# A change to a kernel

A Trainium2 kernel in raw Bass. Each change is traced through the code before it is run; then its result is given, and at the end why.

## The inputs

From the reference program:

~~~python
kernel_name = 'mk_early_fusion_embed_d1_tok_img768_r4_4c2aba'
~~~

The reference program's inputs, by name, type and shape:

~~~text
x: float32 [16, 3, 112, 112]
x_txt: int32 [16, 128]
L0_tok_W: float32 [192, 768]
L0_tok_b: float32 [192]
L0_txt_color_W: float32 [4, 64]
L0_txt_shape_W: float32 [4, 64]
L0_txt_quantity_W: float32 [4, 64]
L0_txt_special_W: float32 [6, 192]
L0_attn_w_qkv: float32 [576, 192]
L0_attn_w_out: float32 [192, 192]
L0_attn_b_out: float32 [192]
L0_ffn_w1: float32 [192, 96]
L0_ffn_b1: float32 [96]
L0_ffn_w2: float32 [96, 8]
L0_ffn_b2: float32 [8]
L0_ffn_down_w: float32 [8, 192, 256]
L0_ffn_down_b: float32 [8, 256]
L0_ffn_up_w: float32 [8, 256, 192]
L0_ffn_gamma: float32 [192]
L0_ffn_beta: float32 [192]
~~~

## The kernel

This version passes the check below. Parts that the changes do not touch are left out, as marked.

~~~python
from contextlib import ExitStack
import numpy as np
import concourse.bass as bass
from concourse import mybir
F32 = mybir.dt.float32
BF16 = mybir.dt.bfloat16
I32 = mybir.dt.int32
ALU = mybir.AluOpType
ACT = mybir.ActivationFunctionType
AX_X = mybir.AxisListType.X
B = 16
NI, NT = 49, 128
N = NI + NT
T = B * N
C = 192
CP = C // 2
H, D = 12, 16
# ... lines 18 to 21 left out
E, ED = 8, 256
LN_EPS = 1e-5
GATE_EPS = 1e-8
BLK = 472
NBLK = T // BLK
TT = 118
SUB = BLK // TT
TPAD = T + 16
QW = 192
REST = N - 128
PW = 64 + REST
UNITS = 3
PAIRS = H // 2
NPAIR = B * PAIRS
PER = 2 * PAIRS
# ... lines 37 to 45 left out
def wait(eng, sem, value):
    if not (isinstance(value, int) and value <= 0):
        eng.wait_ge(sem, value)
# ... lines 49 to 55 left out
def build(nc, a, out):
    with ExitStack() as ctx:
        def sb(name, shape, dt=F32):
            return ctx.enter_context(nc.sbuf_tensor(name, shape, dt))
        def sem(name):
            return ctx.enter_context(nc.semaphore(name))
        bank = [ctx.enter_context(nc.psum_tensor(f"bank{i}", [128, 512], F32)) for i in range(8)]
        parts_dram = nc.dram_tensor("qk_parts", (3, 2 * C, TPAD), BF16).ap()
        hT = sb("hT", [CP, 2, T])
        hn = sb("hn", [CP, 2, TPAD])
        w_tok = sb("w_tok", [128, KP, C])
        b_tok = sb("b_tok", [CP, 2])
# ... lines 68 to 76 stand in the diff
        w_o = sb("w_o", [128, GROUPS, C])
        b_o = sb("b_o", [CP, 2])
        ident = sb("ident", [128, 128])
# ... lines 80 to 87 stand in the diff
        b2 = sb("b2", [TT, E])
        earlier = sb("earlier", [TT, E, E])
        down_b = sb("down_b", [128, 2 * E])
        gamma = sb("gamma", [TT, C])
        beta = sb("beta", [TT, C])
# ... lines 93 to 99 stand in the diff
            v = area[0:shape[0], at:at + words]
            if dt is not F32:
                v = v.bitcast(dt)
            names = ["x", "y", "z"][:len(shape) - 1]
            if len(names) > 1:
                v = v.rearrange(f"p ({' '.join(names)}) -> p {' '.join(names)}",
                                **dict(zip(names[1:], shape[2:])))
            return v, at + words
# ... lines 108 to 111 left out
        for u in range(2):
            q_st[u], o = carve(area_a, o, [128, H, QW], BF16)
            k_st[u], o = carve(area_a, o, [128, H, N], BF16)
        part, o = [None] * 2, 0
        rest = [None] * 2
        for u in range(2):
            part[u], o = carve(area_b, o, [128, 9, BLK], BF16)
# ... lines 119 to 139 stand in the diff
        neg_max = [sb(f"neg_max{u}", [128, UNITS]) for u in range(2)]
        e1 = [sb(f"e1_{u}", [128, UNITS, N]) for u in range(2)]
        sum1 = [sb(f"sum1_{u}", [128, UNITS]) for u in range(2)]
        rsum1 = [sb(f"rsum1_{u}", [128, UNITS]) for u in range(2)]
        att = [sb(f"att{u}", [128, ATW]) for u in range(2)]
# ... lines 145 to 156 stand in the diff
        rank = sb("rank", [TT, NTILE, E])
        shifted = sb("shifted", [TT, NTILE, E])
        expl = sb("expl", [TT, NTILE, E])
        kept = sb("kept", [TT, NTILE, E])
        sum_k = sb("sum_k", [TT, NTILE])
        sum_e = sb("sum_e", [TT, NTILE])
        gate = sb("gate", [TT, NTILE, E])
        gate_b = sb("gate_b", [TT, SUB, E])
        stats = sb("stats", [TT, SUB, 6])
        mv = sb("mv", [TT, SUB, 2])
        rstd_y = sb("rstd_y", [TT, SUB])
        vy = sb("vy", [TT, SUB])
        patch_in, text_in, const_in = sem("patch_in"), sem("text_in"), sem("const_in")
        expert_w_in = sem("expert_w_in")
# ... lines 171 to 178 stand in the diff
        hnb_in = [sem(f"hnb_in{u}") for u in range(2)]
# ... lines 180 to 191 stand in the diff
        IMG_BLKS, IMG_N = 2, NPATCH // 2
        TXT_BLKS, TXT_B = 4, 4
        def batches_before(tokens):
            return -(-tokens // N)
        def blk(t, n, width=BLK):
            return t[:, :, bass.ds(n * BLK, width)]
        CONSTS = 25
        @block.sync
        def _(sp):
            def load(dst, src, s):
                sp.dma_start(dst, src).then_inc(s, 16)
            load(w_tok[:], a["w_tok"], patch_in)
            load(b_tok[:], a["b_tok"], patch_in)
            for k in range(KP):
                load(x_patch[:, k, :], a["x_patch"][:, k, :], patch_in)
            load(tok_i, a["tokens"].partition_broadcast(VOC), text_in)
            for i in range(4):
                load(table[16 * i:16 * i + 16, 0:64], a["color"][i, :].partition_broadcast(16), text_in)
            for i in range(16):
                load(table[4 * i:4 * i + 4, 64:128], a["shape"][i % 4, :].partition_broadcast(4), text_in)
                load(table[4 * i:4 * i + 4, 128:C], a["quantity"], text_in)
# ... lines 213 to 222 stand in the diff
            load(gamma[:], a["gamma"].partition_broadcast(TT), const_in)
            load(beta[:], a["beta"].partition_broadcast(TT), const_in)
            sp.wait_ge(preset, 1)
            for t in range(9):
                load(parts_dram[t // 3, 128 * (t % 3):128 * (t % 3) + 128, T:TPAD], zero[:], pad_stored)
            for n in range(NBLK):
                sp.wait_ge(part_c, 3 * n + 3)
# ... lines 230 to 232 left out
            sp.wait_ge(hn_done, NBLK)
            for u in range(2):
                sp.wait_ge(parts_stored[u], 48 * NBLK // 2)
            sp.wait_ge(pad_stored, 16 * 9)
            sp.wait_ge(embed_txt, 2 * TXT_BLKS)
            sp.wait_ge(embed_img, 2 * IMG_BLKS)
            def loads(it, first, last):
                for u in range(2):
                    tok = it * (2 * N) + u * N
                    wait(sp, v_mm, 2 * it + u - 1)
                    wait(sp, s_mm, PER * it + PAIRS * (u - 1))
                    load(hn_b[u][:], hn[:, :, bass.ds(tok, QW)], hnb_in[u])
                    for s in range(8):
                        rows = slice(16 * s, 16 * s + 16)
                        load(q_st[u][rows], parts_dram[Q_PART[s], 0:C, bass.ds(tok, QW)]
                             .rearrange("(h d) n -> d h n", d=D), stack_in[u])
                        load(k_st[u][rows], parts_dram[K_PART[s], C:2 * C, bass.ds(tok, N)]
                             .rearrange("(h d) n -> d h n", d=D), stack_in[u])
                if first:
# ... lines 252 to 273 stand in the diff
            mm, tp = nc.tensor.matmul, nc.tensor.transpose
            pe.wait_ge(patch_in, 16 * (2 + KP))
            for i in range(IMG_BLKS):
                for m in range(2):
                    for k in range(KP):
                        last = mm(bank[2 * i + m][0:CP, 0:IMG_N], w_tok[:, k, CP * m:CP * m + CP],
                                  x_patch[:, k, IMG_N * i:IMG_N * (i + 1)], start=(k == 0), stop=(k == KP - 1))
                    last.then_inc(embed_mm, 1)
            pe.wait_ge(text_in, 16 * (1 + 4 + 32 + 3))
            pe.wait_ge(onehot_done, 1)
            for i in range(TXT_BLKS):
                for m in range(2):
# ... lines 286 to 288 left out
                    mm(bank[4 + q % 3][0:CP, 0:512], table[:, CP * m:CP * m + CP],
                       onehot[:, 512 * i:512 * i + 512], start=True, stop=True).then_inc(embed_mm, 1)
            def norm(base, n):
                for u in range(2):
                    if base:
                        pe.wait_ge(h_added, batches_before((n + u + 1) * BLK))
# ... lines 295 to 311 stand in the diff
                    pe.wait_ge(hn_done, n + u + 1)
                    for t in range(3):
                        q = 3 * (n + u) + t
                        if q >= 3:
                            pe.wait_ge(rest_a, q - 2)
                        for c in range(2):
                            last = mm(bank[4 + t][:, 0:BLK], w_qk[:, c, 128 * t:128 * t + 128],
                                      hn[:, c, (n + u) * BLK:(n + u + 1) * BLK], start=(c == 0), stop=(c == 1))
                        last.then_inc(qk_mm, 1)
            def attention(it, first, last_it):
                def live(k, unit=1):
                    return (not first or k >= 0) and (not last_it or k < PER // unit)
                def scores(k):
# ... lines 325 to 327 left out
                    wait(pe, exp1_a, PER * it + k - 1)
# ... lines 329 to 333 left out
                    wait(pe, exp1_b, PER * it + k)
                    for e in range(2):
                        last = mm(bank[2][64 * e:64 * e + 64, 0:N], q_st[u][:, h + e, 128:QW],
                                  k_st[u][:, h + e, :], start=True, stop=True)
                    last.then_inc(s_mm, 1)
                def transposes(k):
                    pe.wait_ge(att_done, PER * it + k + 1)
                    wait(pe, exp2_done, PER * it + k)
# ... lines 342 to 348 left out
                    tp(bank[4][:, 0:128], t[:, 128:256], ident[:]).then_inc(tr_mm, 1)
                def values(k):
                    h, u, j = 2 * (k % PAIRS), k // PAIRS % 2, 2 * (k % 2)
                    pe.wait_ge(exp2_done, PER * it + k + 1)
                    if k % 2 == 0:
                        wait(pe, o_out, PER // 2 * it + k // 2)
                    if k % PAIRS == 0:
                        pe.wait_ge(v_out, 2 * it + k // PAIRS + 1)
                    lo, hi = p_lo[k % 2], p_hi[k % 2]
                    o = bank[5][32 * j:32 * j + 32, :]
                    mm(o[:, 0:N], v_lo[u][:, h, :], lo[:, 0:N], start=True, stop=False)
                    mm(o[:, 0:N], v_hi[u][0:REST, h // 2, :], hi[0:REST, 0:N], start=False, stop=True)
                    o = bank[5][32 * j + 32:32 * j + 64, :]
                    for dst, at in ((slice(0, 128), 128 + PW), (slice(128, N), 192)):
                        w = dst.stop - dst.start
                        mm(o[:, dst], v_lo[u][:, h + 1, :], lo[:, at:at + w], start=True, stop=False)
                        last = mm(o[:, dst], v_hi[u][64:PW, h // 2, :], hi[64:PW, dst],
                                  start=False, stop=True)
# ... lines 367 to 374 stand in the diff
                    wait(pe, h_added, 2 * it + b - 2)
                    halves = w_v[:, :, :].rearrange("p c (i e d) -> p c e i d", e=2, d=D)
                    for c in range(2):
                        mm(bank[7][:, 0:C], hn_b[u][:, c, 0:128], w_v[:, c, :], start=(c == 0), stop=(c == 1))
                    for e in range(2):
                        for c in range(2):
                            last = mm(bank[7][64 * e:64 * e + 64, C:C + CP], hn_b[u][:, c, 128:QW],
                                      halves[:, c, e], start=(c == 0), stop=(c == 1))
                    last.then_inc(v_mm, 1)
                def out_proj(b):
                    pe.wait_ge(onorm_done, PER // 2 * it + GROUPS * b + GROUPS)
                    pe.wait_ge(v_out, 2 * it + (min(b + 3, 2) if last_it else b + 3))
                    wait(pe, h_added, 2 * it + b)
                    for m in range(2):
                        for g in range(GROUPS):
                            last = mm(bank[7][0:CP, N * m:N * m + N], w_o[:, g, CP * m:CP * m + CP],
                                      o_norm[b % 2][:, g, :], start=(g == 0), stop=(g == GROUPS - 1))
                    last.then_inc(proj_mm, 1)
                for s in pair_steps(first, last_it):
                    if first and s == -2:
                        v_proj(0)
                    if live(s + 2):
                        scores(s + 2)
                    if live(s):
                        transposes(s)
                    if live(s - 1):
# ... lines 401 to 406 stand in the diff
                        out_proj((s - 10) // PAIRS)
            looped(pe, attention)
            for n in range(0, NBLK, 2):
                norm(NBLK, n)
                for u in range(2):
                    pe.wait_ge(hn_done, NBLK + n + u + 1)
                    for c in range(2):
                        last = mm(bank[4 + u][0:CP, 0:BLK], w1[:, c, :], hn[:, c, (n + u) * BLK:(n + u + 1) * BLK],
                                  start=(c == 0), stop=(c == 1))
                    last.then_inc(g1_mm, 1)
                for u in range(2):
                    pe.wait_ge(g1_done, n + u + 1)
                    wait(pe, logit_done, n + u)
                    for s in range(SUB):
                        last = mm(bank[6][0:TT, E * s:E * s + E], g1[u][:, TT * s:TT * s + TT], w2[:],
                                  start=True, stop=True)
                    last.then_inc(logit_mm, 1)
            pe.wait_ge(expert_w_in, 32)
            pe.wait_ge(logit_done, NBLK)
            def experts(i, first):
                def down(e):
                    for half in range(2):
                        q = 2 * e + half
                        if not (first and q < 4):
                            pe.wait_ge(z_done, 2 * E * i + q - 3)
                        for c in range(2):
                            last = mm(bank[q % 4][:, 0:BLK], w_down[:, c, ED * e + 128 * half:][:, 0:128],
                                      hn[:, c, bass.ds(i * BLK, BLK)], start=(c == 0), stop=(c == 1))
# ... lines 435 to 443 stand in the diff
                        for half in range(2):
                            last = mm(bank[4 + 2 * (e % 2) + s // 2][0:TT, C * (s % 2):C * (s % 2) + C],
                                      z[e % 2][:, half, TT * s:TT * s + TT], w_up[:, 2 * e + half, :],
# ... lines 447 to 460 stand in the diff
                    up(e)
            experts(0, True)
            with pe.Fori(1, NBLK, 1) as i:
                experts(i, False)
        @block.scalar
        def _(act):
            fn = nc.scalar.activation
            act.wait_ge(patch_in, 16 * (2 + KP))
            for i in range(IMG_BLKS):
                for m in range(2):
                    act.wait_ge(embed_mm, 2 * i + m + 1)
                    dst = hT[:, m, i * 8 * N:(i + 1) * 8 * N].rearrange("p (b n) -> p b n", n=N)[:, :, 0:NI]
# ... lines 473 to 485 stand in the diff
                    if n >= 2:
                        act.wait_ge(parts_stored[u], 24 * n)
                    for t in range(3):
                        q = 3 * (n + u) + t
                        act.wait_ge(qk_mm, q + 1)
                        fn(part[u][:, t, :], bank[4 + t][:, 0:BLK], ACT.Copy,
                           scale=qk_scale[:, t:t + 1]).then_inc(part_a, 1)
                        act.wait_ge(rest_a, q + 1)
                        fn(part[u][:, 3 + t, :], rest[u][:, t, :], ACT.Copy).then_inc(part_b, 1)
            def attention(it, first, last_it):
                def live(k, unit=1):
                    return (not first or k >= 0) and (not last_it or k < PER // unit)
                def exp1(k):
                    act.wait_ge(max_done, PER * it + k + 1)
                    src = [bank[k % 2][:, 0:N], bank[k % 2][:, N:2 * N], bank[2][:, 0:N]]
                    for w in (2, 0, 1):
                        ins = fn(e1[k % 2][:, w, :], src[w], ACT.Exp, bias=neg_max[k % 2][:, w:w + 1],
                                 accum_out=sum1[k % 2][:, w:w + 1])
                        if w == 2:
                            ins.then_inc(exp1_b, 1)
                    ins.then_inc(exp1_a, 1)
                def exp2(k):
                    act.wait_ge(tr_mm, PER * it + k + 1)
                    wait(act, pv_mm, PER * it + k - 1)
                    fn(p_lo[k % 2][:], bank[3][:, 0:T0W], ACT.Exp)
                    fn(p_hi[k % 2][:], bank[4][:, 0:N], ACT.Exp).then_inc(exp2_done, 1)
                def out_raw(g):
# ... lines 513 to 522 stand in the diff
                    fn(v_hi[b % 2][:, :, 0:D], bank[7][:, C:C + CP].rearrange("p (h d) -> p h d", d=D),
                       ACT.Copy).then_inc(v_out, 1)
                for s in pair_steps(first, last_it):
                    if first and s == -1:
# ... lines 527 to 534 stand in the diff
                        exp2(s - 1)
# ... lines 536 to 541 stand in the diff
                    act.wait_ge(g1_mm, n + u + 1)
                    fn(g1[u][:], bank[4 + u][0:CP, 0:BLK], ACT.Gelu, bias=b1[:]).then_inc(g1_done, 1)
            act.wait_ge(route_dve, 1)
            fn(expl[:], shifted[:], ACT.Exp).then_inc(route_exp, 1)
            def experts(i, first):
                for e in range(E):
                    for half in range(2):
                        act.wait_ge(down_mm, 2 * E * i + 2 * e + half + 1)
                        if half == 0 and not (first and e < 2):
# ... lines 551 to 562 stand in the diff
        @block.vector
# ... lines 564 to 573 stand in the diff
                .then_inc(onehot_done, 1)
            for i in range(TXT_BLKS):
                for m in range(2):
                    q = 2 * i + m
                    dve.wait_ge(embed_mm, 2 * IMG_BLKS + q + 1)
                    dst = hT[:, m, i * TXT_B * N:(i + 1) * TXT_B * N].rearrange("p (b n) -> p b n", n=N)[:, :, NI:N]
                    v.scalar_tensor_tensor(
# ... lines 581 to 599 stand in the diff
                for t in range(3):
                    dve.wait_ge(part_a, 3 * n + t + 1)
                    if n >= 2 and t == 0:
                        dve.wait_ge(part_c, 3 * (n - 1))
                    v.scalar_tensor_tensor(
# ... lines 605 to 611 stand in the diff
                def live(k, unit=1):
                    return (not first or k >= 0) and (not last_it or k < PER // unit)
                def maxima(k):
                    dve.wait_ge(s_mm, PER * it + k + 1)
# ... lines 616 to 619 left out
                def normalise(k):
                    dve.wait_ge(exp1_a, PER * it + k + 1)
                    v.reciprocal(rsum1[k % 2][:], sum1[k % 2][:]).then_inc(rsum_done, 1)
                    wait(dve, tr_mm, PER * it + k - 1)
                    dve.wait_ge(rsum_done, PER * it + k + 1)
                    for w, (at, mask) in enumerate(((0, mask_a), (AT1, mask_r), (AT2, mask_b))):
                        ins = v.scalar_tensor_tensor(
# ... lines 627 to 636 stand in the diff
                        h = hT[:, m, bass.ds(it * (2 * N) + b * N, N)]
                        ins = v.scalar_tensor_tensor(out=h, in0=bank[7][0:CP, N * m:N * m + N],
                                                     scalar=b_o[:, m:m + 1], in1=h, op0=ALU.add, op1=ALU.add)
                    ins.then_inc(h_added, 1)
# ... lines 641 to 646 stand in the diff
                        normalise(s)
                    if (s - 11) % PAIRS == 0 and live((s - 11) // PAIRS, PAIRS):
                        add_out((s - 11) // PAIRS)
            looped(dve, attention)
            def logits(n):
                dve.wait_ge(logit_mm, n + 1)
# ... lines 653 to 663 stand in the diff
            of_e = logit[:].unsqueeze(3).to_broadcast([TT, NTILE, E, E])
            of_j = logit[:].unsqueeze(2).to_broadcast([TT, NTILE, E, E])
            flat = [TT, NTILE, E * E]
# ... lines 667 to 670 left out
            v.tensor_tensor(shifted[:], logit[:], top[:].unsqueeze(2).to_broadcast([TT, NTILE, E]),
                            ALU.subtract).then_inc(route_dve, 1)
# ... lines 673 to 675 left out
            v.tensor_tensor(ge, ge, tri, ALU.mult).then_inc(fin_dve, 1)
# ... lines 677 to 679 left out
            v.tensor_reduce(rank[:], cmp_gt[:], AX_X, ALU.add).then_inc(fin_dve, 1)
            dve.wait_ge(fin_dve, 6)
            dve.wait_ge(route_exp, 1)
            v.scalar_tensor_tensor(out=kept[:].rearrange("p t e -> p (t e)"), in0=rank[:].rearrange("p t e -> p (t e)"),
                                   scalar=1.5, in1=expl[:].rearrange("p t e -> p (t e)"),
                                   op0=ALU.is_lt, op1=ALU.mult).then_inc(fin_dve, 1)
            v.tensor_reduce(sum_e[:], expl[:], AX_X, ALU.add).then_inc(fin_dve, 1)
            dve.wait_ge(fin_dve, 7)
            v.tensor_reduce(sum_k[:], kept[:], AX_X, ALU.add).then_inc(fin_dve, 1)
            dve.wait_ge(fin_dve, 9)
            v.scalar_tensor_tensor(out=sum_k[:], in0=sum_e[:], scalar=GATE_EPS, in1=sum_k[:],
                                   op0=ALU.mult, op1=ALU.add).then_inc(fin_dve, 1)
            dve.wait_ge(fin_dve, 10)
            v.reciprocal(sum_e[:], sum_k[:]).then_inc(fin_dve, 1)
            dve.wait_ge(fin_dve, 11)
            v.tensor_tensor(gate[:], kept[:], sum_e[:].unsqueeze(2).to_broadcast([TT, NTILE, E]),
                            ALU.mult).then_inc(fin_dve, 1)
# ... lines 697 to 716 stand in the diff
                    ins = v.bn_stats(stats[:, s, :], acc[:, s, :])
                ins.then_inc(fin_dve, 1)
                dve.wait_ge(fin_dve, 13 + 3 * i)
                dve.sem_inc(stats_seen, 1)
                for s in range(SUB):
                    ins = v.bn_aggr(mv[:, s, :], stats[:, s, :])
                ins.then_inc(mv_done, 1)
                dve.wait_ge(rstdy_done, i + 1)
                dve.wait_ge(mv_done, i + 1)
                for s in range(SUB):
                    ins = v.tensor_scalar(acc[:, s, :], acc[:, s, :], mv[:, s, 0:1], rstd_y[:, s:s + 1],
                                          ALU.subtract, ALU.mult)
                ins.then_inc(fin_dve, 1)
                dve.wait_ge(fin_dve, 14 + 3 * i)
# ... lines 731 to 739 stand in the diff
        @block.gpsimd
        def _(pool):
# ... lines 742 to 751 stand in the diff
                    for t in range(3):
                        pool.wait_ge(part_b, 3 * (n + u) + t + 1)
                        g.tensor_tensor(part[u][:, 6 + t, :], rest[u][:, t, :], part[u][:, 3 + t, :],
# ... lines 755 to 772 stand in the diff
                g.tensor_tensor(rstd_y[:], vy[:], neg_half[0:TT, :].to_broadcast([TT, SUB]), ALU.pow)\
                    .then_inc(rstdy_done, 1)
            experts(0, True)
            with pool.Fori(1, NBLK, 1) as i:
                experts(i, False)
def constants():
    f = np.float32
    q = np.arange(128)
    k = np.arange(N)
    def mask(rows):
        return np.where((rows % NUM)[:, None] == (k % NUM)[None, :], f(0.5), f(1.0)).astype(f)
    pos = np.arange(NT, dtype=f)[:, None]
    inv = np.exp(-(np.arange(0, C, 2, dtype=f) / f(C)) * f(np.log(10000.0))).astype(f)
    ang = (pos * inv).astype(f)
    pe = np.stack([np.sin(ang), np.cos(ang)], axis=-1).reshape(NT, C).astype(f)
    scale = np.where(np.arange(2 * C) < C, f(D) ** f(-0.5), f(1.0)).astype(f)
    e = np.arange(E)
# ... lines 790 to 797 stand in the diff
        "ident": np.eye(128, dtype=f),
# ... lines 799 to 805 stand in the diff
    import concourse.bacc as bacc
    from concourse.bass_utils import run_bass_kernel_spmd
    i = {k: np.asarray(v) for k, v in inputs.items()}
    def chunks(w):
        return w.reshape(2, CP, -1).transpose(1, 0, 2)
    w_o = np.zeros((4, 32, GROUPS, C), np.float32)
    w_o[:, :D] = i["L0_attn_w_out"].T.reshape(GROUPS, 4, D, C).transpose(1, 2, 0, 3)
# ... lines 813 to 837 left out
~~~

## The check

Each version is built for the chip and then run in the instruction-level simulator with its race detector on. The run must end, and the outputs must be finite and agree with the reference within bounds. A version can fail by a data race, a semaphore race, a deadlock, NaN or inf, wrong values, a read of memory that it has not written, or a refusal by the build. The simulator fills memory that was never written with NaN and refuses most reads of bytes that still belong to an earlier tile. The race detector takes semaphore waits and drains, with what follows from them, as order. Queue order serves between TensorE's matmuls and transposes, except in the row-tile case below; on another engine it does not order a compute instruction's write after an earlier compute instruction's read, whatever the distance. It also counts as data races, when nothing orders them, two engines on one PSUM bank and 32-partition quadrant, reads included; two matmuls from different row tiles of one tiling mode into one bank and quadrant; and two Pool instructions in which different Q7 cores both read or both write the same 16 partitions, the cores being counted from each operand's start partition. A wait on an engine's compute instruction covers its earlier compute instructions. Most reads of SBUF or PSUM bytes last written under another tensor's name are refused, padding included.

## Change 1, to the kernel above

~~~diff
--- before.py
+++ after.py
@@ -68,9 +68,9 @@
         table = sb("table", [VOC, C])
         iota = sb("iota", [VOC, 1])
         pe_sb = sb("pe_sb", [CP, 2, NT])
-        mean_w = sb("mean_w", [CP, CP])
         neg_half = sb("neg_half", [128, 1])
         eps = sb("eps", [TT, 1])
+        one = sb("one", [128, 1])
         w_qk = sb("w_qk", [CP, 2, 2 * C])
         qk_scale = sb("qk_scale", [128, 3])
         w_v = sb("w_v", [CP, 2, C])
@@ -80,8 +80,6 @@
         mask_a = sb("mask_a", [128, N])
         mask_r = sb("mask_r", [128, N])
         mask_b = sb("mask_b", [128, N])
-        sel = sb("sel", [128, 128])
-        neg_one = sb("neg_one", [128, 1])
         w1 = sb("w1", [CP, 2, CP])
         b1 = sb("b1", [CP, 1])
         w2 = sb("w2", [CP, E])
@@ -93,7 +91,7 @@
         zero = sb("zero", [128, 16], BF16)
         area_a = sb("area_a", [128, 8960])
         area_b = sb("area_b", [128, 7168])
-        area_c = sb("area_c", [128, 6080])
+        area_c = sb("area_c", [128, 7264])
         def carve(area, at, shape, dt=F32):
             n = int(np.prod(shape[1:]))
             words = n if dt is not BF16 else n // 2
@@ -119,21 +117,18 @@
             rest[u], o = carve(area_b, o, [128, 3, BLK])
         w_down, o = carve(area_b, 0, [CP, 2, E * ED])
         w_up, o = carve(area_b, o, [128, 2 * E, C])
-        xc, sq, var_eps, rstd, o = [None] * 2, [None] * 2, [None] * 2, [None] * 2, 0
-        for u in range(2):
-            xc[u], o = carve(area_c, o, [CP, 2, BLK])
-            sq[u], o = carve(area_c, o, [CP, 2, BLK])
-            var_eps[u], o = carve(area_c, o, [CP, BLK])
-            rstd[u], o = carve(area_c, o, [CP, BLK])
-        z, o = [None] * 2, 0
+        NTILE = NBLK * SUB
+        h2b, o = carve(area_a, 0, [TT, NTILE, C])
+        xn, o = carve(area_c, 0, [TT, NTILE, C])
+        z = [None] * 2
         for u in range(2):
             z[u], o = carve(area_c, o, [128, 2, BLK])
-        xb_n, o = carve(area_c, o, [CP, 2, BLK])
-        xb_h, o = carve(area_c, o, [CP, 2, BLK])
         acc, o = carve(area_c, o, [TT, SUB, C])
-        h2b, o = carve(area_c, o, [TT, SUB, C])
         y_out = sb("y_out", [TT, SUB, C])
-        h2t = sb("h2t", [TT, SUB, C])
+        n_stats = sb("n_stats", [TT, NTILE, 6])
+        n_mv = sb("n_mv", [TT, NTILE, 2])
+        n_var = sb("n_var", [TT, NTILE])
+        n_rstd = sb("n_rstd", [TT, NTILE])
         hn_b = [sb(f"hn_b{u}", [CP, 2, QW]) for u in range(2)]
         v_lo = [sb(f"v_lo{u}", [128, H, 2 * D]) for u in range(2)]
         v_hi = [sb(f"v_hi{u}", [128, PAIRS, 2 * D]) for u in range(2)]
@@ -145,12 +140,11 @@
         p_lo = [sb(f"p_lo{u}", [128, T0W]) for u in range(2)]
         p_hi = [sb(f"p_hi{u}", [128, N]) for u in range(2)]
         o_raw = [sb(f"o_raw{u}", [128, N]) for u in range(2)]
-        sum2 = sb("sum2", [128, N])
-        rsum2 = sb("rsum2", [128, N])
+        rsum2 = sb("rsum2", [128, 2, 4])
+        rsum2_rep = sb("rsum2_rep", [128, 2, 4, 2 * D])
         o_norm = [sb(f"o_norm{u}", [128, GROUPS, N]) for u in range(2)]
         g1 = [sb(f"g1_{u}", [CP, BLK]) for u in range(2)]
         logit = sb("logit", [TT, NBLK * SUB, E])
-        NTILE = NBLK * SUB
         cmp_ge = sb("cmp_ge", [TT, NTILE, E, E])
         cmp_gt = sb("cmp_gt", [TT, NTILE, E, E])
         top = sb("top", [TT, NTILE])
@@ -171,8 +165,9 @@
         preset = sem("preset")
         onehot_done, embed_mm, embed_img, embed_txt = (sem(n) for n in
             ("onehot_done", "embed_mm", "embed_img", "embed_txt"))
-        mean_mm, centred, squared, var_mm, var_out, rstd_done, hn_done = (sem(n) for n in
-            ("mean_mm", "centred", "squared", "var_mm", "var_out", "rstd_done", "hn_done"))
+        h_tp, n_stat, n_mv_done, n_var_done, n_rstd_done, xn_done, xn_tp, hn_done, h2_out, h2b_done = (
+            sem(n) for n in ("h_tp", "n_stat", "n_mv_done", "n_var_done", "n_rstd_done", "xn_done", "xn_tp",
+                             "hn_done", "h2_out", "h2b_done"))
         qk_mm, part_a, rest_a, part_b, part_c, pad_stored = (sem(n) for n in
             ("qk_mm", "part_a", "rest_a", "part_b", "part_c", "pad_stored"))
         parts_stored = [sem(f"parts_stored{u}") for u in range(2)]
@@ -180,12 +175,12 @@
         stack_in = [sem(f"stack_in{u}") for u in range(2)]
         s_mm, max_done, exp1_b, exp1_a, rsum_done, att_done, tr_mm, exp2_done, pv_mm = (sem(n) for n in
             ("s_mm", "max_done", "exp1_b", "exp1_a", "rsum_done", "att_done", "tr_mm", "exp2_done", "pv_mm"))
-        v_mm, v_out, o_out, sum2_mm, sum2_out, rsum2_done, onorm_done, proj_mm, h_added = (sem(n) for n in
-            ("v_mm", "v_out", "o_out", "sum2_mm", "sum2_out", "rsum2_done", "onorm_done", "proj_mm", "h_added"))
+        v_mm, v_out, o_out, sum2_tp, rsum2_done, rep_done, rsum2_tp, onorm_done, proj_mm, h_added = (sem(n) for n in
+            ("v_mm", "v_out", "o_out", "sum2_tp", "rsum2_done", "rep_done", "rsum2_tp", "onorm_done", "proj_mm", "h_added"))
         g1_mm, g1_done, logit_mm, logit_done, route_dve, route_exp = (sem(n) for n in
             ("g1_mm", "g1_done", "logit_mm", "logit_done", "route_dve", "route_exp"))
-        down_mm, z_done, up_mm, acc_done, xb_in, trx_mm, xn_out, h2_out, h2b_done = (sem(n) for n in
-            ("down_mm", "z_done", "up_mm", "acc_done", "xb_in", "trx_mm", "xn_out", "h2_out", "h2b_done"))
+        down_mm, z_done, up_mm, acc_done = (sem(n) for n in
+            ("down_mm", "z_done", "up_mm", "acc_done"))
         gate_cp, fin_dve, stats_seen, mv_done, vy_done, rstdy_done, y_done, y_stored = (sem(n) for n in
             ("gate_cp", "fin_dve", "stats_seen", "mv_done", "vy_done", "rstdy_done", "y_done", "y_stored"))
         block = ctx.enter_context(nc.Block())
@@ -213,10 +208,10 @@
             load(table[64:VOC, :], a["special"], text_in)
             load(iota[:], a["iota"], text_in)
             load(pe_sb[:], a["pe"], text_in)
-            for dst, name in ((mean_w, "mean_w"), (neg_half, "neg_half"), (eps, "eps"), (w_qk, "w_qk"),
+            for dst, name in ((neg_half, "neg_half"), (eps, "eps"), (w_qk, "w_qk"),
                               (qk_scale, "qk_scale"), (w_v, "w_v"), (w_o, "w_o"), (b_o, "b_o"),
                               (ident, "ident"), (mask_a, "mask_a"), (mask_b, "mask_b"), (mask_r, "mask_r"),
-                              (sel, "sel"), (neg_one, "neg_one"), (w1, "w1"),
+                              (w1, "w1"),
                               (b1, "b1"), (w2, "w2"), (earlier, "earlier"), (down_b, "down_b")):
                 load(dst[:], a[name], const_in)
             load(b2[:], a["b2"].partition_broadcast(TT), const_in)
@@ -252,22 +247,12 @@
                     load(w_down, a["w_down"], expert_w_in)
                     load(w_up, a["w_up"], expert_w_in)
             looped(sp, loads)
-            sp.wait_ge(hn_done, 2 * NBLK)
-            sp.wait_ge(logit_mm, NBLK)
-            def load_xb(i):
-                wait(sp, trx_mm, 2 * i)
-                load(xb_n, blk(hn, i), xb_in)
-                load(xb_h, blk(hT, i), xb_in)
             out_v = out.rearrange("(t p) c -> p t c", p=TT)
-            load_xb(0)
-            with sp.Fori(0, NBLK - 1, 1) as i:
-                sp.wait_ge(trx_mm, 2 * i + 2)
-                load(xb_n, blk(hn, i + 1), xb_in)
-                load(xb_h, blk(hT, i + 1), xb_in)
+            sp.wait_ge(y_done, 1)
+            sp.dma_start(out_v[:, 0:SUB, :], y_out[:]).then_inc(y_stored, 16)
+            with sp.Fori(1, NBLK, 1) as i:
                 sp.wait_ge(y_done, i + 1)
                 sp.dma_start(out_v[:, bass.ds(i * SUB, SUB), :], y_out[:]).then_inc(y_stored, 16)
-            sp.wait_ge(y_done, NBLK)
-            sp.dma_start(out_v[:, (NBLK - 1) * SUB:, :], y_out[:]).then_inc(y_stored, 16)
             sp.wait_ge(y_stored, 16 * NBLK)
         @block.tensor
         def _(pe):
@@ -295,17 +280,22 @@
                     else:
                         pe.wait_ge(embed_img, 2 * IMG_BLKS)
                         pe.wait_ge(embed_txt, 2 * TXT_BLKS)
-                    for c in range(2):
-                        last = mm(bank[u][0:CP, 0:BLK], mean_w[:], hT[:, c, (n + u) * BLK:(n + u + 1) * BLK],
-                                  start=(c == 0), stop=(c == 1))
-                    last.then_inc(mean_mm, 1)
-                for u in range(2):
-                    pe.wait_ge(squared, base + n + u + 1)
-                    for c in range(2):
-                        last = mm(bank[2 + u][0:CP, 0:BLK], mean_w[:], sq[u][:, c, :],
-                                  start=(c == 0), stop=(c == 1))
-                    last.then_inc(var_mm, 1)
-            pe.wait_ge(const_in, 16 * 22)
+                    for s in range(SUB):
+                        t = SUB * (n + u) + s
+                        for c in range(2):
+                            last = tp(bank[2 * u + s // 2][0:TT, C * (s % 2) + CP * c:][:, 0:CP],
+                                      hT[:, c, TT * t:TT * t + TT], ident[0:CP, 0:CP])
+                    last.then_inc(h_tp, 1)
+                for u in range(2):
+                    pe.wait_ge(xn_done, base + n + u + 1)
+                    if base:
+                        pe.wait_ge(h2_out, n + u + 1)
+                    for s in range(SUB):
+                        for c in range(2):
+                            last = tp(bank[2 * u + c][0:CP, TT * s:TT * s + TT],
+                                      xn[:, SUB * (n + u) + s, CP * c:CP * c + CP], ident[0:TT, 0:TT])
+                    last.then_inc(xn_tp, 1)
+            pe.wait_ge(const_in, 16 * 19)
             for n in range(0, NBLK, 2):
                 norm(0, n)
                 for u in range(2):
@@ -367,8 +357,14 @@
                     last.then_inc(pv_mm, 1)
                 def sums(g):
                     pe.wait_ge(o_out, PER // 2 * it + g + 1)
-                    wait(pe, sum2_out, PER // 2 * it + g)
-                    mm(bank[6][:, 0:N], sel[:], o_raw[g % 2][:], start=True, stop=True).then_inc(sum2_mm, 1)
+                    wait(pe, onorm_done, PER // 2 * it + g)
+                    tp(bank[6][:, 0:128], o_raw[g % 2][:, 0:128], ident[:])
+                    tp(bank[6][0:REST, 128:256], o_raw[g % 2][:, 128:N], ident[:]).then_inc(sum2_tp, 1)
+                def sums_back(g):
+                    pe.wait_ge(rep_done, PER // 2 * it + g + 1)
+                    rep = rsum2_rep[:].rearrange("p c j d -> p c (j d)")
+                    tp(bank[6][:, 256:384], rep[:, 0, :], ident[:])
+                    tp(bank[6][:, 384:384 + REST], rep[0:REST, 1, :], ident[0:REST, 0:REST]).then_inc(rsum2_tp, 1)
                 def v_proj(b):
                     u = b % 2
                     pe.wait_ge(hnb_in[u], it * 16 + 16 * (b // 2) + 16)
@@ -401,6 +397,8 @@
                         values(s - 1)
                     if s % 2 == 1 and live((s - 3) // 2, 2):
                         sums((s - 3) // 2)
+                    if s % 2 == 0 and live((s - 4) // 2, 2):
+                        sums_back((s - 4) // 2)
                     if (s + 4) % PAIRS == 0 and live((s + 4) // PAIRS, PAIRS) and (s >= 0):
                         v_proj((s + 4) // PAIRS)
                     if (s - 10) % PAIRS == 0 and live((s - 10) // PAIRS, PAIRS):
@@ -435,9 +433,6 @@
                         last.then_inc(down_mm, 1)
                 def up(e):
                     pe.wait_ge(z_done, 2 * E * i + 2 * e + 2)
-                    if e < 2:
-                        pe.wait_ge(xn_out, i + 1)
-                        pe.wait_ge(h2_out, i + 1)
                     if not (first and e < 2):
                         pe.wait_ge(acc_done, E * i + e - 1)
                     for s in range(SUB):
@@ -447,14 +442,6 @@
                                       start=(half == 0), stop=(half == 1))
                     last.then_inc(up_mm, 1)
                 down(0)
-                pe.wait_ge(xb_in, 32 * i + 32)
-                wait(pe, acc_done, E * i)
-                for k, src in enumerate((xb_n, xb_h)):
-                    for s in range(SUB):
-                        for c in range(2):
-                            last = tp(bank[4 + 2 * k + s // 2][0:TT, C * (s % 2) + CP * c:][:, 0:CP],
-                                      src[:, c, TT * s:TT * s + TT], ident[0:CP, 0:CP])
-                    last.then_inc(trx_mm, 1)
                 for e in range(E):
                     if e + 1 < E:
                         down(e + 1)
@@ -473,13 +460,19 @@
                     fn(dst, bank[2 * i + m][0:CP, 0:IMG_N].rearrange("p (b n) -> p b n", n=NI), ACT.Identity,
                        bias=b_tok[:, m:m + 1]).then_inc(embed_img, 1)
             def norm(base, n):
-                for u in range(2):
-                    act.wait_ge(centred, base + n + u + 1)
-                    fn(sq[u], xc[u], ACT.Square).then_inc(squared, 1)
-                for u in range(2):
-                    act.wait_ge(var_mm, base + n + u + 1)
-                    fn(var_eps[u], bank[2 + u][0:CP, 0:BLK], ACT.Copy, bias=LN_EPS).then_inc(var_out, 1)
-            act.wait_ge(const_in, 16 * 22)
+                if base:
+                    for u in range(2):
+                        act.wait_ge(h_tp, base + n + u + 1)
+                        for s in range(0, SUB, 2):
+                            ins = fn(h2b[:, SUB * (n + u) + s:SUB * (n + u) + s + 2, :],
+                                     bank[2 * u + s // 2][0:TT, 0:2 * C], ACT.Copy)
+                        ins.then_inc(h2_out, 1)
+                for u in range(2):
+                    act.wait_ge(xn_tp, base + n + u + 1)
+                    for c in range(2):
+                        ins = fn(hn[:, c, (n + u) * BLK:(n + u + 1) * BLK], bank[2 * u + c][0:CP, 0:BLK], ACT.Copy)
+                    ins.then_inc(hn_done, 1)
+            act.wait_ge(const_in, 16 * 19)
             for n in range(0, NBLK, 2):
                 norm(0, n)
                 for u in range(2):
@@ -513,10 +506,6 @@
                     act.wait_ge(pv_mm, PER * it + 2 * g + 2)
                     wait(act, onorm_done, PER // 2 * it + g - 1)
                     fn(o_raw[g % 2][:], bank[5][:, 0:N], ACT.Copy).then_inc(o_out, 1)
-                def sum_copy(g):
-                    act.wait_ge(sum2_mm, PER // 2 * it + g + 1)
-                    wait(act, rsum2_done, PER // 2 * it + g)
-                    fn(sum2[:], bank[6][:, 0:N], ACT.Copy).then_inc(sum2_out, 1)
                 def v_copy(b):
                     act.wait_ge(v_mm, 2 * it + b + 1)
                     fn(v_lo[b % 2][:, :, 0:D], bank[7][:, 0:C].rearrange("p (h d) -> p h d", d=D), ACT.Copy)
@@ -527,8 +516,6 @@
                         v_copy(0)
                     if s % 2 == 1 and live((s - 3) // 2, 2):
                         out_raw((s - 3) // 2)
-                    if s % 2 == 0 and live((s - 4) // 2, 2):
-                        sum_copy((s - 4) // 2)
                     if live(s + 1):
                         exp1(s + 1)
                     if live(s - 1):
@@ -536,6 +523,8 @@
                     if (s + 3) % PAIRS == 0 and live((s + 3) // PAIRS, PAIRS) and s >= 0:
                         v_copy((s + 3) // PAIRS)
             looped(act, attention)
+            for u in range(2):
+                act.wait_ge(hnb_in[u], 16 * B // 2)
             for n in range(0, NBLK, 2):
                 norm(NBLK, n)
                 for u in range(2):
@@ -551,12 +540,6 @@
                             act.wait_ge(up_mm, E * i + e - 1)
                         fn(z[e % 2][:, half, :], bank[(2 * e + half) % 4][:, 0:BLK], ACT.Gelu,
                            bias=down_b[:, 2 * e + half:2 * e + half + 1]).then_inc(z_done, 1)
-                    if e == 0:
-                        act.wait_ge(trx_mm, 2 * i + 2)
-                        wait(act, h2b_done, i)
-                        for s in range(0, SUB, 2):
-                            ins = fn(h2t[:, s:s + 2, :], bank[6 + s // 2][0:TT, 0:2 * C], ACT.Copy)
-                        ins.then_inc(h2_out, 1)
             experts(0, True)
             with act.Fori(1, NBLK, 1) as i:
                 experts(i, False)
@@ -564,10 +547,12 @@
         def _(dve):
             v = nc.vector
             v.memset(hn[:, :, T:TPAD], 0.0)
+            v.memset(one[:], 1.0)
             for u in range(2):
                 v.memset(v_lo[u][:], 1.0)
                 v.memset(v_hi[u][:], 1.0)
                 v.memset(att[u][:], 0.0)
+            v.memset(bank[6][:], 1.0)
             v.memset(zero[:], 0.0).then_inc(preset, 1)
             dve.wait_ge(text_in, 16 * (1 + 4 + 32 + 3))
             v.tensor_scalar(onehot, tok_i, float(VOC - 1), iota[:, 0:1], ALU.min, ALU.is_equal)\
@@ -581,19 +566,30 @@
                         out=dst, in0=bank[4 + q % 3][0:CP, :].rearrange("p (b n) -> p b n", n=NT),
                         scalar=float(C) ** 0.5, in1=pe_sb[:, m, :].unsqueeze(1).to_broadcast([CP, TXT_B, NT]),
                         op0=ALU.mult, op1=ALU.add).then_inc(embed_txt, 1)
-            def both(t):
-                return t.unsqueeze(1).to_broadcast([CP, 2, BLK])
-            def norm(base, n, after):
-                for u in range(2):
-                    dve.wait_ge(mean_mm, base + n + u + 1)
-                    v.tensor_tensor(xc[u], blk(hT, n + u), both(bank[u][0:CP, 0:BLK]), ALU.subtract)\
-                        .then_inc(centred, 1)
-                for u in range(2):
-                    dve.wait_ge(rstd_done, base + n + u + 1)
-                    dve.wait_ge(centred, base + n + u + 1)
-                    v.tensor_tensor(blk(hn, n + u), xc[u], both(rstd[u]), ALU.mult).then_inc(hn_done, 1)
-                    after(u)
-            dve.wait_ge(const_in, 16 * 22)
+            def norm(base, n):
+                for u in range(2):
+                    k = base + n + u + 1
+                    t0 = SUB * (n + u)
+                    dve.wait_ge(h_tp, k)
+                    for s in range(SUB):
+                        ins = v.bn_stats(n_stats[:, t0 + s, :],
+                                         bank[2 * u + s // 2][0:TT, C * (s % 2):C * (s % 2) + C])
+                    ins.then_inc(n_stat, 1)
+                    dve.wait_ge(n_stat, k)
+                    for s in range(SUB):
+                        ins = v.bn_aggr(n_mv[:, t0 + s, :], n_stats[:, t0 + s, :])
+                    ins.then_inc(n_mv_done, 1)
+                for u in range(2):
+                    k = base + n + u + 1
+                    dve.wait_ge(n_rstd_done, k)
+                    if base:
+                        dve.wait_ge(h2_out, n + u + 1)
+                    for s in range(SUB):
+                        t = SUB * (n + u) + s
+                        ins = v.tensor_scalar(xn[:, t, :], bank[2 * u + s // 2][0:TT, C * (s % 2):C * (s % 2) + C],
+                                              n_mv[:, t, 0:1], n_rstd[:, t:t + 1], ALU.subtract, ALU.mult)
+                    ins.then_inc(xn_done, 1)
+            dve.wait_ge(const_in, 16 * 19)
             dve.wait_ge(embed_img, 2 * IMG_BLKS)
             dve.wait_ge(embed_txt, 2 * TXT_BLKS)
             def split(n):
@@ -605,7 +601,7 @@
                         out=rest[n % 2][:, t, :], in0=bank[4 + t][:, 0:BLK], scalar=qk_scale[:, t:t + 1],
                         in1=part[n % 2][:, t, :], op0=ALU.mult, op1=ALU.subtract).then_inc(rest_a, 1)
             for n in range(0, NBLK, 2):
-                norm(0, n, lambda u: None)
+                norm(0, n)
                 split(n)
                 split(n + 1)
             def attention(it, first, last_it):
@@ -627,10 +623,15 @@
                             out=att[k % 2][:, at:at + N], in0=e1[k % 2][:, w, :],
                             scalar=rsum1[k % 2][:, w:w + 1], in1=mask[:], op0=ALU.mult, op1=ALU.mult)
                     ins.then_inc(att_done, 1)
+                def reciprocals(g):
+                    dve.wait_ge(sum2_tp, PER // 2 * it + g + 1)
+                    wait(dve, rep_done, PER // 2 * it + g)
+                    sums = bank[6][:, 0:256].rearrange("p (c j d) -> p c j d", c=2, j=4)[:, :, :, D]
+                    v.reciprocal(rsum2[:], sums).then_inc(rsum2_done, 1)
                 def scale_out(g):
-                    dve.wait_ge(rsum2_done, PER // 2 * it + g + 1)
+                    dve.wait_ge(rsum2_tp, PER // 2 * it + g + 1)
                     v.tensor_tensor(o_norm[g // GROUPS % 2][:, g % GROUPS, :], o_raw[g % 2][:],
-                                    rsum2[:], ALU.mult).then_inc(onorm_done, 1)
+                                    bank[6][:, 256:256 + N], ALU.mult).then_inc(onorm_done, 1)
                 def add_out(b):
                     dve.wait_ge(proj_mm, 2 * it + b + 1)
                     for m in range(2):
@@ -641,6 +642,8 @@
                 for s in pair_steps(first, last_it):
                     if s % 2 == 1 and live((s - 5) // 2, 2):
                         scale_out((s - 5) // 2)
+                    if s % 2 == 0 and live((s - 4) // 2, 2):
+                        reciprocals((s - 4) // 2)
                     if live(s + 1):
                         maxima(s + 1)
                     if live(s):
@@ -653,11 +656,8 @@
                 v.tensor_tensor(logit[:, SUB * n:SUB * n + SUB, :],
                                 bank[6][0:TT, 0:SUB * E].rearrange("p (s e) -> p s e", e=E),
                                 b2[:].unsqueeze(1).to_broadcast([TT, SUB, E]), ALU.add).then_inc(logit_done, 1)
-            for u in range(2):
-                dve.wait_ge(hnb_in[u], 16 * B // 2)
-            dve.wait_ge(h_added, B)
             for n in range(0, NBLK, 2):
-                norm(NBLK, n, lambda u: None)
+                norm(NBLK, n)
                 logits(n)
                 logits(n + 1)
             dve.wait_ge(logit_done, NBLK)
@@ -697,20 +697,16 @@
             dve.wait_ge(fin_dve, 12)
             def experts(i, first):
                 v.tensor_copy(gate_b[:], gate[:, bass.ds(i * SUB, SUB), :]).then_inc(gate_cp, 1)
-                dve.wait_ge(trx_mm, 2 * i + 1)
                 wait(dve, y_done, i)
-                for s in range(0, SUB, 2):
-                    ins = v.tensor_copy(acc[:, s:s + 2, :].rearrange("p s c -> p (s c)"), bank[4 + s // 2][0:TT, 0:2 * C])
-                ins.then_inc(xn_out, 1)
                 dve.wait_ge(gate_cp, i + 1)
-                dve.wait_ge(xn_out, i + 1)
                 for e in range(E):
                     dve.wait_ge(up_mm, E * i + e + 1)
                     wait(dve, acc_done, E * i + e)
                     for s in range(SUB):
+                        before = acc[:, s, :] if e else xn[:, bass.ds(i * SUB + s, 1), :].squeeze(1)
                         ins = v.scalar_tensor_tensor(
                             out=acc[:, s, :], in0=bank[4 + 2 * (e % 2) + s // 2][0:TT, C * (s % 2):C * (s % 2) + C],
-                            scalar=gate_b[:, s, e:e + 1], in1=acc[:, s, :], op0=ALU.mult, op1=ALU.add)
+                            scalar=gate_b[:, s, e:e + 1], in1=before, op0=ALU.mult, op1=ALU.add)
                     ins.then_inc(acc_done, 1)
                 dve.wait_ge(acc_done, E * i + E)
                 for s in range(SUB):
@@ -731,9 +727,9 @@
                 v.tensor_tensor(acc, acc, gamma[:].unsqueeze(1).to_broadcast([TT, SUB, C]), ALU.mult)\
                     .then_inc(fin_dve, 1)
                 dve.wait_ge(fin_dve, 15 + 3 * i)
-                dve.wait_ge(h2b_done, i + 1)
+                dve.wait_ge(h2b_done, 1)
                 wait(dve, y_stored, 16 * i)
-                v.tensor_tensor(y_out[:], acc, h2b, ALU.add).then_inc(y_done, 1)
+                v.tensor_tensor(y_out[:], acc, h2b[:, bass.ds(i * SUB, SUB), :], ALU.add).then_inc(y_done, 1)
             experts(0, True)
             with dve.Fori(1, NBLK, 1) as i:
                 experts(i, False)
@@ -742,10 +738,16 @@
             g = nc.gpsimd
             def norm(base, n):
                 for u in range(2):
-                    pool.wait_ge(var_out, base + n + u + 1)
-                    g.tensor_tensor(rstd[u], var_eps[u], neg_half[0:CP, :].to_broadcast([CP, BLK]), ALU.pow)\
-                        .then_inc(rstd_done, 1)
-            pool.wait_ge(const_in, 16 * 22)
+                    k = base + n + u + 1
+                    t = slice(SUB * (n + u), SUB * (n + u + 1))
+                    pool.wait_ge(n_mv_done, k)
+                    g.tensor_tensor(n_var[:, t], n_mv[:, t, 1], eps[:].to_broadcast([TT, SUB]), ALU.add)\
+                        .then_inc(n_var_done, 1)
+                    pool.wait_ge(n_var_done, k)
+                    g.tensor_tensor(n_rstd[:, t], n_var[:, t], neg_half[0:TT, :].to_broadcast([TT, SUB]), ALU.pow)\
+                        .then_inc(n_rstd_done, 1)
+            pool.wait_ge(preset, 1)
+            pool.wait_ge(const_in, 16 * 19)
             for n in range(0, NBLK, 2):
                 norm(0, n)
                 for u in range(2):
@@ -755,18 +757,19 @@
                                         ALU.subtract).then_inc(part_c, 1)
             def attention(it, first, last_it):
                 for j in range(PER // 2):
-                    pool.wait_ge(sum2_out, PER // 2 * it + j + 1)
-                    wait(pool, onorm_done, PER // 2 * it + j)
-                    g.tensor_tensor(rsum2[:], sum2[:], neg_one[:].to_broadcast([128, N]), ALU.pow)\
-                        .then_inc(rsum2_done, 1)
+                    pool.wait_ge(rsum2_done, PER // 2 * it + j + 1)
+                    wait(pool, rsum2_tp, PER // 2 * it + j)
+                    g.tensor_tensor(rsum2_rep[:].rearrange("p c j d -> p (c j) d"),
+                                    rsum2[:].rearrange("p c j -> p (c j)").unsqueeze(2).to_broadcast([128, 8, 2 * D]),
+                                    one[:].unsqueeze(2).to_broadcast([128, 8, 2 * D]), ALU.mult)\
+                        .then_inc(rep_done, 1)
             looped(pool, attention)
             for n in range(0, NBLK, 2):
                 norm(NBLK, n)
+            pool.wait_ge(h2_out, NBLK)
+            g.tensor_tensor(h2b, h2b, beta[:].unsqueeze(1).to_broadcast([TT, NTILE, C]), ALU.add)\
+                .then_inc(h2b_done, 1)
             def experts(i, first):
-                pool.wait_ge(h2_out, i + 1)
-                wait(pool, y_done, i)
-                g.tensor_tensor(h2b, h2t[:], beta[:].unsqueeze(1).to_broadcast([TT, SUB, C]), ALU.add)\
-                    .then_inc(h2b_done, 1)
                 pool.wait_ge(mv_done, i + 1)
                 g.tensor_tensor(vy[:], mv[:, :, 1], eps[:].to_broadcast([TT, SUB]), ALU.add).then_inc(vy_done, 1)
                 pool.wait_ge(vy_done, i + 1)
@@ -790,8 +793,6 @@
     return {
         "iota": np.arange(VOC, dtype=f)[:, None],
         "pe": pe.T.reshape(2, CP, NT).transpose(1, 0, 2),
-        "mean_w": np.full((CP, CP), 1.0 / C, f),
-        "neg_one": np.full((128, 1), -1.0, f),
         "eps": np.full((TT, 1), LN_EPS, f),
         "neg_half": np.full((128, 1), -0.5, f),
         "qk_scale": scale.reshape(3, 128).T,
@@ -799,7 +800,6 @@
         "mask_a": mask(q),
         "mask_b": mask(128 + q % 64),
         "mask_r": np.roll(mask(q), REST, axis=1),
-        "sel": (q[:, None] == q[None, :] // 32 * 32 + D).astype(f),
         "earlier": np.broadcast_to((e[None, :] < e[:, None]).astype(f), (TT, E, E)),
     }
 def kernel(**inputs):
~~~

### Trace

1. Hunks in order.
- Tensors: `mean_w`, `sel`, `neg_one`, `sum2`, `h2t` go; `one`, `n_stats`, `n_mv`, `n_var`, `n_rstd`, `rsum2` [128,2,4] and `rsum2_rep` come. `area_c` is 7264 words; `xn` lies in area_c, `h2b` in area_a.
- Semaphores: `h_tp`, `n_stat`, `n_mv_done`, `n_var_done`, `n_rstd_done`, `xn_done`, `xn_tp`, `sum2_tp`, `rep_done`, `rsum2_tp` are new.
- Sync: three constants fewer, no `load_xb`, a new output loop.
- Tensor: `norm` transposes hT into banks 0-3, then xn back into banks 0-3; `sums` and `sums_back` use bank 6; the expert transposes go.
- Scalar: `norm` copies banks to `h2b` (second pass only) and to `hn`; `sum_copy` goes; an `hnb_in` wait is added.
- Vector: memsets of `one` and bank 6, `bn_stats`/`bn_aggr` norm, `reciprocals`, `scale_out` from bank 6, experts seeded from `xn`.
- Pool: variance and power for the norm, `rsum2_rep` broadcast, one beta add over all of `h2b`.

2. Constants count. The list holds neg_half, eps, w_qk, qk_scale, w_v, w_o, b_o, ident, mask_a, mask_b, mask_r, w1, b1, w2, earlier, down_b: 16, and b2, gamma, beta make 19. This agrees with `16 * 19` on all four engines.

3. Space. T = 2832, NBLK = 6, SUB = 4, NTILE = 24. `xn` takes 4608 words, `z` 2*944 = 1888, `acc` 768: exactly 7264. `h2b` takes 4608 of 8960. Net growth is 1689 - 1347 = 342 words, about 1.4 KiB per partition. ATW is in left-out lines, so the total cannot be formed exactly; with about 600 words for it, the sum is near 52,700 words, or 210.9 kB, under the limit of about 208 KiB (about 212,800 bytes). Tight, but nothing printed exceeds it.

4. First-pass norm, n=0. PE writes u=0 to banks 0,1 and u=1 to banks 2,3, after `embed_img` 4, so the embedding reads of those banks are over. DVE waits `h_tp` 1, runs `bn_stats` on banks 0,1, then waits `n_stat` and runs `bn_aggr`. Pool waits `n_mv_done`, adds eps, waits `n_var_done`, raises to -0.5. DVE waits `n_rstd_done`, which covers n_mv, and writes `xn` from the bank. PE waits `xn_done` 1 before overwriting banks 0,1. ACT waits `xn_tp` and reads; its `hn_done` is waited by PE for both u before the next norm's transposes. ACT does not touch banks 0-3 before `xn_tp` here, since `if base:` is false. No conflict arises in this pass.

5. Bank 6 in attention: do the readers and writers alternate? For g=0, `sums` is at s=3, `reciprocals` at s=4 behind `sum2_tp`, Pool behind `rsum2_done`, `sums_back` behind `rep_done`, `scale_out` behind `rsum2_tp`; `sums(1)` waits `onorm_done` 1. The chain holds for g=1 and for the last group too, since all counts are PER//2*it + g. DVE and PE never hold bank 6 together. A cycle is not found either: DVE at step 4 reaches `reciprocals` first, having needed only scores PE issued at earlier steps.

6. Are the rows 49..127 of bank 6 columns 128:256, read by `reciprocals`, written? `v.memset(bank[6][:], 1.0)` precedes `preset`, and the qk products overwrite all 128 rows afterwards under the same tensor name. Those results go into rows of `rsum2_rep` which `rep[0:REST, 1, :]` excludes. A zero there would be needed for inf; no printed line produces one. `one` is written before `preset`, which Pool waits for.

7. Row sums: `v_lo` columns D..2D hold 1.0, so in each 32-wide group offset D is a sum; after the transpose the view `[:, :, :, D]` picks it for four heads and two token chunks. `rsum2_rep` spreads it over 32 columns and transposes back to [128, 177] at 256:433. Values agree with the old selector.

8. Second-pass norm, base = 6, n=0, u=0. PE waits `h_added`, transposes into banks 0,1, and signals `h_tp` 7. Two engines wait on that value alone. ACT: `act.wait_ge(h_tp, base + n + u + 1)` then `fn(h2b[...], bank[2 * u + s // 2][0:TT, 0:2 * C], ACT.Copy)`, reading bank 0 then bank 1. DVE: `dve.wait_ge(h_tp, k)` with k = 7, then `v.bn_stats(n_stats[:, t0 + s, :], bank[2 * u + s // 2]...)`, reading bank 0 for s=0,1 and bank 1 for s=2,3. Is there an order between the two?

9. Following the waits: DVE's `dve.wait_ge(h2_out, n + u + 1)` stands in the second `for u` loop, in front of `tensor_scalar`, after the `bn_stats`. ACT has no wait on `n_stat` or `n_mv_done`; its next wait is `h_tp` 8, then `xn_tp`. ACT's `hnb_in` waits concern the DMA of `hn`. So ACT's copy of bank 0, partitions 0..117, and DVE's statistics of the same bank and partitions are both released by `h_tp` 7 with nothing between. The Trainium skill's PSUM page says a ScalarE read with a VectorE read on one bank and quadrant raises the collision, different columns included. All four quadrants are touched by both engines. The same happens for u=1 on banks 2,3 at `h_tp` 8, and for n=2 and n=4. The guard on `h2_out` protects only the later DVE read and the PE overwrite.

10. Remaining places. `hn` rewritten by ACT: prior DMA reads are covered by `hnb_in` 128. `h2b` over area_a: ACT writes it after `h_tp`, which follows the PE products of attention that read `q_st` and `k_st`. The Pool add waits `h2_out` 6; DVE waits `h2b_done` 1 before `y_out`. With e=0 the expert sum reads `xn` and writes `acc`, after `y_done` i. The output loop stores block 0, then 1..5, with matching `y_stored` counts. `h_tp` values reach 12 and every waiter uses base+n+u+1 up to 12, so no hang appears. PE's expert `up(0)` writes banks 4,5 after `logit_done` and, for later blocks, behind `acc_done`, so the removed `xn_out`/`h2_out` waits leave no gap.

11. Weighing. No fault shows before the second norm. There, ACT's `h2b` copy and DVE's `bn_stats` read the same PSUM banks and quadrants unordered, on every block, and the check counts reads against reads. Values would be right in the simulator, so the expected report is a data race on banks 0-3. The only rival is a tight SBUF total, which seems to fit.

Verdict before the run: it fails with a data race (chance of passing: 4 in 100).

### Result

The version failed with a data race.

~~~text
PsumBankConflict: PSUM bank conflict (core 0): Activation READ(bank0) and the earlier DVE READ(bank0) both use PSUM bank 0, partitions 0-31, and nothing orders them: the earlier instruction is DVE instruction #815 and engine Activation is only synchronized with DVE instructions through #811.
Prior Instruction I-3592 : DVE BNStats out=[dt.float32@n_stats_set+6:[[144, 118], [1, 6]]] in=[dt.float32@bank0_set+192:[[512, 118], [1, 192]]] 
Current Instruction I-2699 : ACT Activation wait:S[h_tp]>=7 out=[dt.float32@area_a_set:[[8960, 118], [1, 384]]] in=[dt.float32@bank0_set:[[512, 118], [1, 384]], 0, 1, 0] func=ActivationFunctionType.Copy 
~~~

## Trying a fix

Step 9 found this. In the message Activation I-2699 waits only `h_tp` 7, while DVE `BNStats` #815 also reads bank 0; Activation knows DVE through #811. A repair can order the copy after the statistics, for which `n_stat` already exists.

~~~diff
--- before.py
+++ after.py
@@ -463,5 +463,5 @@
                 if base:
                     for u in range(2):
-                        act.wait_ge(h_tp, base + n + u + 1)
+                        act.wait_ge(n_stat, base + n + u + 1)
                         for s in range(0, SUB, 2):
                             ins = fn(h2b[:, SUB * (n + u) + s:SUB * (n + u) + s + 2, :],
~~~

`n_stat` rises on the last `bn_stats` of a block, itself behind `h_tp`, so the copy follows both the transposes and the statistics on either bank pair. `h2_out` still holds back `tensor_scalar` and the overwrite. The statistics need nothing from this copy, so no cycle arises. Counts match at 7 to 12. The remaining risk is a fault in the rest of the second norm or in the experts, which the stopped run may have hidden. Chance of passing: 88 in 100.

The patched version passed the check.

The pass confirms that the wait on `n_stat` removes the reported conflict and that no later fault shows in the simulator; the patched version was not run on a chip. The patch cures the fault and keeps the whole change. It gives up the overlap of the `h2b` copy with the same block's statistics. Moving DVE's guarded `h2_out` wait in front of `bn_stats` would be another place, with the opposite order; it was not tried.

## Why change 1 failed

The deciding rule, in the check and on the Trainium skill's PSUM page, is that two engines on one bank and quadrant conflict, reads included. Before the change the two engines read different banks: DVE 0 and 1 and ACT 2 and 3 in the norm, DVE 4 and 5 and ACT 6 and 7 in the expert copies. When such reads overlap on a chip, the values read would be likely to be wrong (this kernel on a chip: not run).

The trace in hindsight. The verdict was right, with the right cause; steps 8 and 9 decided it. Recounted: 19 constants, 4608 + 1888 + 768 = 7264 words, and `h_tp` 7 to 12 in the second pass agree. Two details are wrong, neither of which bears on the verdict: in step 3, 342 words are 1368 bytes, about 1.3 KiB and not 1.4; in step 5, DVE on its way to `reciprocals` has not needed only scores, since `normalise` also waits on `exp1_a` and on `tr_mm` from PE's earlier transposes. Step 3 rested on left-out lines and a guess for ATW; the failure came in the check, after a build, so the failing version's SBUF fit is settled. The pass of the patched version settles, for the simulator, the doubts about bank 6 and the removed expert waits.

To carry over. When a change makes a second engine read a PSUM bank and quadrant that another engine also reads or writes, check that waits order the read against each of those accesses; a wait of both readers on the same producer semaphore does not by itself order one reader against the other.
